# A change to a kernel

A Trainium2 kernel in raw Bass. Each change is traced through the code before it is run; then its result is given, and at the end why.

## The inputs

The reference program's inputs, by name, type and shape:

~~~text
x: float32 [6250, 128]
src: int32 [206250]
dst: int32 [206250]
edge_attr_2: float32 [206250, 2]
edge_attr_5: float32 [206250, 5]
edge_weight: float32 [206250]
L0_gnn_Wk: float32 [128, 128]
L0_gnn_bk: float32 [128]
L0_gnn_Wq: float32 [128, 128]
L0_gnn_bq: float32 [128]
L0_gnn_Wv: float32 [128, 128]
L0_gnn_bv: float32 [128]
L0_gnn_rel_att: float32 [8, 16]
L0_gnn_rel_msg: float32 [8, 16, 16]
L1_gnn_Wm1: float32 [128, 5]
L1_gnn_bm1: float32 [128]
L1_gnn_Wm2: float32 [128, 128]
L1_gnn_bm2: float32 [128]
L1_gnn_Wm3: float32 [128, 128]
L1_gnn_bm3: float32 [128]
L1_gnn_ln_g: float32 [256]
L1_gnn_ln_b: float32 [256]
L1_gnn_Wu1: float32 [214, 256]
L1_gnn_bu1: float32 [214]
L1_gnn_Wu2: float32 [172, 214]
L1_gnn_bu2: float32 [172]
L1_gnn_Wu3: float32 [128, 172]
L1_gnn_bu3: float32 [128]
L2_gnn_W_lin: float32 [128, 128]
L2_gnn_att: float32 [4, 32]
L2_gnn_W_eb: float32 [4, 1]
L2_gnn_bias: float32 [128]
L2_gnn_W_res: float32 [128, 128]
L3_gnn_weight: float32 [128, 4, 32]
L3_gnn_att_weight: float32 [4, 64]
L3_gnn_bias: float32 [128]
~~~

## The kernel

This version passes the check below. Parts that the changes do not touch are left out, as marked.

~~~python
from contextlib import ExitStack
import concourse.bass as bass
from concourse import mybir
ALU = mybir.AluOpType
ACT = mybir.ActivationFunctionType
F32 = mybir.dt.float32
I32 = mybir.dt.int32
BF16 = mybir.dt.bfloat16
AX = mybir.AxisListType
P = 128
N = 6250
E = 206250
D = 128
NB = -(-N // P) + 1
NBX = NB + 2
NP = NB * P
EC = -(-E // P)
EP = EC * P
RUNS = 4
RUN = EC // RUNS
assert RUN * RUNS == EC
ELAST = E - (P - 1) * EC
CH = 6
REC = 8
GROW = CH * REC
U = 4
SLAB = 512
SLABS = -(-(E // CH + 2 * NB + 4 * U) // SLAB)
NCMAX = SLABS * SLAB
LEAD = 3
MX = 6 * CH
# ... lines 32 to 37 left out
BIG = 1.0e30
FLOOR = -1.0e29
RESET = -2.0e29
HUGE = 3.0e38
EPS = 1e-5
U1, U2 = 214, 172
class Tick:
    def __init__(self, sem, by=1):
        self.sem, self.by, self.n = sem, by, 0
# ... lines 47 to 50 left out
def program(nc, dbg, x, src, dst, ea2, ea5, ew, w, out):
    ctx = ExitStack()
    with ctx:
        def sb(name, shape, dt=F32):
            return ctx.enter_context(nc.sbuf_tensor(name, shape, dt))
        def phase(stage, *args):
            with nc.cleanup_on_exit():
                stage(nc, t, s, *args)
        def dram(name, shape, dt=F32):
            return nc.dram_tensor(name, shape, dt, kind="Internal").ap()
# ... lines 61 to 95 left out
def prep(nc, t, s, dst, src, ew, ea2, ea5, x):
    with ExitStack() as ctx:
        def sb(name, shape, dt=F32):
            return ctx.enter_context(nc.sbuf_tensor(name, shape, dt))
        def sem(name):
            return nc.alloc_semaphore(name)
        W = EC + CH - 1
        Q = 52
        NQ = EC // Q
# ... lines 105 to 139 left out
        ps = ctx.enter_context(nc.psum_tensor("ps_prep", [P, 4, 512], F32))
# ... lines 141 to 151 left out
        def overlapped(a, width):
            return bass.AP(tensor=a.tensor, offset=0, ap=[[EC * width, P - 1], [1, W * width]])
        block = ctx.enter_context(nc.Block())
        @block.vector
        def _(v):
# ... lines 157 to 243 left out
        def _(p):
            nc.gpsimd.iota(fi[:], [[1, P]], base=0, channel_multiplier=0, allow_small_or_imprecise_dtypes=True).then_inc(iotas, 1)
            nc.gpsimd.iota(pi[:], [[1, 1]], base=0, channel_multiplier=1, allow_small_or_imprecise_dtypes=True).then_inc(iotas, 1)
            nc.gpsimd.iota(nval[:], [[P, NB]], base=0, channel_multiplier=1, allow_small_or_imprecise_dtypes=True).then_inc(iotas, 1)
            p.wait_ge(dst_out, 16)
            p.wait_ge(vec.sem, at["cii"])
            for b in range(NB):
                if b >= 4:
                    p.wait_ge(vec.sem, at["fine", b - 4])
                nc.gpsimd.indirect_dma_start(out=drow[:, b % 4, :], out_offset=None, in_=t["dstf"],
                                             in_offset=bass.IndirectOffsetOnAxis(ap=cii[:, b:b + 1], axis=0),
                                             ).then_inc(got_row[b % 4], 16)
            p.wait_ge(vec.sem, at["info"])
            p.wait_ge(x_in, 32)
            for b in range(NB):
                nc.gpsimd.indirect_dma_start(out=t["info"], out_offset=bass.IndirectOffsetOnAxis(ap=ranki[:, b:b + 1], axis=0),
                                             in_=info[:, b, :], in_offset=None).then_inc(sorted_out, 16)
        @block.tensor
        def _(pe):
            pe.wait_ge(vec.sem, at["dstr"])
            for r in range(RUNS):
                e = (r + 1) * RUN - 1
                mm = nc.tensor.matmul(ps[:, 0, r * P:(r + 1) * P], dstr[:, e:e + 1].to_broadcast([P, P]), s["ident"][:], start=True, stop=True)
            mat(mm)
            pe.wait_ge(vec.sem, at["ptr"])
            nc.tensor.matmul(ps[:, 1, 0:NB], sh1[:], ptr[:, 0:NB], start=True, stop=False)
            mat(nc.tensor.matmul(ps[:, 1, 0:NB], sh2[:], ptr[:, 1:NB + 1], start=False, stop=True))
            pe.wait_ge(vec.sem, at["cum", NB - 1])
            mat(nc.tensor.matmul(ps[:, 0, 0:P], oneb[:], cum[:, NB, :], start=True, stop=True))
            for g in range(-(-NB // 4)):
                if g >= 2:
                    pe.wait_ge(vec.sem, at["pre", g - 2])
                for j in range(min(4, NB - 4 * g)):
                    b = 4 * g + j
                    nc.tensor.matmul(ps[:, 2 + g % 2, j * P:(j + 1) * P], oneb[:], cum[:, b, :], start=True, stop=False)
                    last = nc.tensor.matmul(ps[:, 2 + g % 2, j * P:(j + 1) * P], ltri[:], oh[:, b, :], start=False, stop=True)
                mat(last)
        @block.scalar
        def _(a):
            a.wait_ge(ld_edge, 16 * 8)
            a.wait_ge(vec.sem, at["reduced"])
            for q in range(NQ):
                if q >= 2:
                    a.wait_ge(rows_out[q % 2], 16 * (q // 2))
                o = rowq[:, q % 2, :, :].rearrange("p e (j c) -> p e j c", c=REC)
                def span(tile, width, c, n):
                    return bass.AP(tensor=tile[:].tensor, offset=q * Q * width + c,
                                   ap=[[W * width, P], [width, Q], [width, CH], [1, n]])
                nc.scalar.activation(o[:, :, :, 0:1], span(srci, 1, 0, 1), ACT.Copy)
                nc.scalar.activation(o[:, :, :, 1:2], span(wgt, 1, 0, 1), ACT.Copy)
                nc.scalar.activation(o[:, :, :, 2:3], span(at2, 2, 0, 1), ACT.Copy)
                nc.scalar.activation(o[:, :, :, 3:8], span(at5, 5, 0, 5), ACT.Copy).then_inc(piece, 1)
        @block.sync
        def _(sp):
            sp.wait_ge(vec.sem, at["pad_dst"])
            sp.dma_start(dsti[0:P - 1, :], bass.AP(tensor=dst.tensor, offset=0, ap=[[EC, P - 1], [1, EC]])).then_inc(ld_dst, 16)
            sp.dma_start(dsti[P - 1:P, 0:ELAST], bass.AP(tensor=dst.tensor, offset=(P - 1) * EC, ap=[[ELAST, 1], [1, ELAST]])).then_inc(ld_dst, 16)
            sp.wait_ge(vec.sem, at["pads"])
            for a, tile, wd in ((src, srci[:], 1), (ew, wgt[:], 1), (ea2, at2[:].rearrange("p a b -> p (a b)"), 2),
                                (ea5, at5[:].rearrange("p a b -> p (a b)"), 5)):
                sp.dma_start(tile[0:P - 1, :], overlapped(a, wd)).then_inc(ld_edge, 16)
                sp.dma_start(tile[P - 1:P, 0:ELAST * wd], bass.AP(tensor=a.tensor, offset=(P - 1) * EC * wd, ap=[[ELAST * wd, 1], [1, ELAST * wd]])).then_inc(ld_edge, 16)
            sp.wait_ge(vec.sem, at["dstr"])
            sp.dma_start(t["dstf"].rearrange("(p r) e -> p (r e)", r=RUNS), dstr[:]).then_inc(dst_out, 16)
            whole = N // P
            sp.dma_start(info[:, 0:whole, 0:D], x[0:whole * P, :].rearrange("(b p) d -> p b d", p=P)).then_inc(x_in, 16)
            sp.dma_start(info[0:N - whole * P, whole, 0:D], x[whole * P:N, :]).then_inc(x_in, 16)
            recs = t["recs"].rearrange("(p e) w -> p e w", p=P)
            for q in range(NQ):
                sp.wait_ge(piece, q + 1)
                sp.dma_start(recs[:, q * Q:(q + 1) * Q, :], rowq[:, q % 2, :, :]).then_inc(rows_out[q % 2], 16)
            sp.wait_ge(sorted_out, 16 * NB)
            back = t["info"].rearrange("(b p) c -> p b c", p=P)
            sp.dma_start(infp[:], back[:, :, D:D + 4]).then_inc(info_in, 16)
            sp.dma_start(s["xp"][:, 0:NB, :], back[:, :, 0:D]).then_inc(info_in, 16)
            sp.wait_ge(info_in, 32)
            sp.wait_ge(rows_out[0], 16 * (-(-NQ // 2)))
            sp.wait_ge(rows_out[1], 16 * (NQ // 2))
def chunk_tables(nc, t, s):
    with ExitStack() as ctx:
        def sb(name, shape, dt=F32):
            return ctx.enter_context(nc.sbuf_tensor(name, shape, dt))
        def sem(name):
            return nc.alloc_semaphore(name)
# ... lines 328 to 338 left out
        after = sb("after", [NB, 1])
# ... lines 340 to 348 left out
        ps = ctx.enter_context(nc.psum_tensor("ps_tab", [P, 6, 512], F32))
# ... lines 350 to 358 left out
        at = {}
        block = ctx.enter_context(nc.Block())
        VS = 9
        @block.vector
# ... lines 363 to 413 left out
        def _(p):
            nc.gpsimd.iota(fi[:], [[1, SLAB]], base=0, channel_multiplier=0, allow_small_or_imprecise_dtypes=True).then_inc(iotas, 1)
            nc.gpsimd.iota(pi[:], [[1, 1]], base=0, channel_multiplier=1, allow_small_or_imprecise_dtypes=True).then_inc(iotas, 1)
            p.wait_ge(vec.sem, at["counts"])
            slabs = p.value_load(s["cnt"][0:1, 1:2], min_val=1, max_val=SLABS)
            p.wait_ge(slab_out, slabs * 32 + 16)
        @block.tensor
        def _(pe):
            mat(nc.tensor.transpose(ps[0:NB, 0, 0:P], s["ptrp"][:], s["ident"][:]))
            mat(nc.tensor.transpose(ps[0:NB, 1, 0:P], s["degp"][:], s["ident"][:]))
            pe.wait_ge(vec.sem, at["first_in"])
            nc.tensor.matmul(ps[0:NB, 2, 0:1], lowtri[:], nch[:], start=True, stop=True)
            mat(nc.tensor.matmul(ps[0:1, 3, 0:1], s["ones"][0:NB, 0:1], nch[:], start=True, stop=True))
            pe.wait_ge(vec.sem, at["counts"])
            slabs = pe.value_load(s["cnt"][0:1, 1:2], min_val=1, max_val=SLABS)
            with pe.Fori(0, slabs) as k:
                pe.wait_ge(slab_hot, k + 1)
                pe.wait_ge(slab_v, k * VS + 2)
                nc.tensor.matmul(ps[:, 0, :], ptrT[:], one[:], start=True, stop=False)
                nc.tensor.matmul(ps[:, 0, :], chs[:], jj[:], start=False, stop=True)
                nc.tensor.matmul(ps[:, 1, :], degT[:], one[:], start=True, stop=False)
                nc.tensor.matmul(ps[:, 1, :], mch[:], jj[:], start=False, stop=True)
                nc.tensor.matmul(ps[:, 2, :], s["ones"][0:NB, :], jj[:], start=True, stop=True)
                nc.tensor.matmul(ps[:, 3, :], pib[:], one[:], start=True, stop=True).then_inc(slab_mat, 1)
        @block.sync
        def _(sp):
            sp.wait_ge(vec.sem, at["counts"])
            sp.dma_start(t["blk"][:, 0:LEAD], lead[:, 0:LEAD]).then_inc(slab_out, 16)
            sp.wait_ge(slab_out, 16)
            slabs = sp.value_load(s["cnt"][0:1, 1:2], min_val=1, max_val=SLABS)
            with sp.Fori(0, slabs) as k:
                to_tab = sp.snap(k * (4 * SLAB))
                to_blk = sp.snap(k * SLAB + LEAD)
                sp.wait_ge(slab_ready, k + 1)
                sp.dma_start(t["tab"][:, bass.ds(to_tab, 4 * SLAB)], tab[:].rearrange("p c w -> p (c w)")).then_inc(slab_out, 16)
                sp.dma_start(t["blk"][:, bass.ds(to_blk, SLAB)], blk[:]).then_inc(slab_out, 16)
def row_stats(nc, v, st6, mv, done, width):
    def step(ins, n):
        ins.then_inc(done, 1)
        v.wait_ge(done, n)
# ... lines 454 to 461 left out
def project_rows(nc, t, s, layer, w):
    with ExitStack() as ctx:
        def sb(name, shape, dt=F32):
            return ctx.enter_context(nc.sbuf_tensor(f"{name}_{layer}", shape, dt))
        def sem(name):
            return nc.alloc_semaphore(f"{name}_{layer}")
# ... lines 468 to 477 left out
        RR = 5
        UN = 2 * RR
# ... lines 480 to 485 left out
        ps_t = ctx.enter_context(nc.psum_tensor(f"ps_t_{layer}", [P, 2, 512], F32))
        ps_r = ctx.enter_context(nc.psum_tensor(f"ps_r_{layer}", [P, 2, 512], F32))
        ps_w = ctx.enter_context(nc.psum_tensor(f"ps_w_{layer}", [P, 512], F32))
# ... lines 489 to 505 left out
        ld_n = [0]
        block = ctx.enter_context(nc.Block())
        @block.sync
        def _(sp):
# ... lines 510 to 512 left out
            def spread(a):
                return bass.AP(tensor=a.tensor, offset=0, ap=[[0, P], [1, D]])
# ... lines 515 to 569 left out
                do(nc.vector.tensor_scalar(rb[:, 0:heads], hmask[:], col[:, 0:1], 0.6, ALU.mult, ALU.mult), "w0")
                v.wait_ge(mat.sem, 1)
                do(nc.vector.tensor_copy(rhs[:, D:D + H2], ps_w[:, 0:H2]), "w1")
            else:
                do(nc.vector.tensor_scalar(rb[:, 0:heads], hmask[:], col[:, 0:1], None, ALU.mult))
                do(nc.vector.tensor_scalar(rb[:, heads:], hmask[:], col[:, 1:2], None, ALU.mult), "w0")
                v.wait_ge(mat.sem, 1)
                do(nc.vector.tensor_copy(rhs[:, D:D + 2 * H2], ps_w[:, 0:2 * H2]), "w1")
            if layer != 0:
                for u in range(RR):
                    do(nc.vector.memset(rows[:, u, 0:V2].rearrange("p (h k) -> p h k", h=H2)[:, :, K2:], 1.0))
            v.wait_ge(var_ok, 1)
            do(nc.vector.reciprocal(rstd[:], rstd[:]))
            def normalise(b, u):
                nc.vector.tensor_scalar(xn[:, u, :], s["xp"][:, bass.ds(b, 1), :].rearrange("p a b -> p (a b)"),
                                        mv[:, bass.ds(b, 1), 0:1].rearrange("p a b -> p (a b)"),
                                        rstd[:, bass.ds(b, 1)], ALU.subtract, ALU.mult).then_inc(xn_ready, 1)
            normalise(0, 0)
            normalise(1, 1)
            v.sem_inc(evacuated, 2)
            v.sem_inc(product, 2)
            with v.Fori(0, NB // UN) as i:
                for u in range(UN):
                    b = i * UN + u
                    m, q = u % 2, u % RR
                    v.wait_ge(turned, b + 1)
                    normalise(b + 2, m)
                    v.wait_ge(product, b + 3)
                    v.wait_ge(row_out[q], i * 32 + (16 if u < RR else 32))
                    r, pr = rows[:, q, :], ps_r[:, m, :]
                    nc.vector.tensor_copy(idx[:, q:q + 1], s["nid"][:, bass.ds(b, 1)])
                    if layer == 0:
                        nc.vector.tensor_tensor(r[:, 0:D + H0], pr[:, 0:D + H0], bias[:, 0:D + H0], ALU.add)
                        nc.vector.tensor_tensor(
                            r[:, D + H0:].rearrange("p (h k) -> p h k", h=H0)[:, :, 0:K0],
                            pr[:, D + H0:2 * D + H0].rearrange("p (h k) -> p h k", h=H0),
                            bias[:, D + H0:2 * D + H0].rearrange("p (h k) -> p h k", h=H0), ALU.add).then_inc(row_ready, 1)
                        nc.vector.tensor_tensor(s["tgt"][:, bass.ds(b, 1), :].rearrange("p a b -> p (a b)"),
                                                pr[:, 2 * D + H0:3 * D + H0], bias[:, 2 * D + H0:], ALU.add).then_inc(evacuated, 1)
                        continue
                    vals = r[:, 0:V2].rearrange("p (h k) -> p h k", h=H2)[:, :, 0:K2]
                    nc.vector.tensor_copy(vals, pr[:, 0:D].rearrange("p (h k) -> p h k", h=H2))
                    if layer == 2:
                        nc.vector.tensor_copy(r[:, V2:], pr[:, D:D + H2]).then_inc(row_ready, 1)
                        nc.vector.tensor_copy(s["tgt"][:, bass.ds(b, 1), :].rearrange("p a b -> p (a b)"), pr[:, 0:D])
                        nc.vector.tensor_copy(s["tsc"][:, bass.ds(b, 1), :].rearrange("p a b -> p (a b)"), pr[:, D:D + H2])
                        nc.vector.tensor_tensor(s["xp"][:, bass.ds(b, 1), :].rearrange("p a b -> p (a b)"),
                                                s["xp"][:, bass.ds(b, 1), :].rearrange("p a b -> p (a b)"),
                                                pr[:, D + H2:cols], ALU.add).then_inc(evacuated, 1)
                    else:
                        nc.vector.tensor_copy(r[:, V2:], pr[:, D + H2:D + 2 * H2]).then_inc(row_ready, 1)
                        nc.vector.tensor_copy(s["tsc"][:, bass.ds(b, 1), :].rearrange("p a b -> p (a b)"),
                                              pr[:, D:D + H2]).then_inc(evacuated, 1)
        @block.scalar
        def _(a):
            a.wait_ge(vec.sem, at["w0"])
            a.wait_ge(stats2, 6)
            nc.scalar.activation(rstd[:], mv[:, :, 1], ACT.Sqrt, bias=s["eps"][:, 0:1]).then_inc(var_ok, 1)
            with a.Fori(0, NB // UN) as i:
                for u in range(UN):
                    m = u % 2
                    a.wait_ge(turned, i * UN + u + 1)
                    a.wait_ge(product, i * UN + u + 1)
                    nc.scalar.activation(hT[:, m, :], ps_t[:, m, 0:P], ACT.Relu).then_inc(h_ready, 1)
        @block.tensor
        def _(pe):
            pe.wait_ge(vec.sem, at["w0"])
            if layer == 0:
                nc.tensor.matmul(ps_w[:, 0:H0], nat[:, 0, :], rb[:, 0:H0], start=True, stop=True)
                nc.tensor.matmul(ps_w[:, H0:D + H0], nat[:, 1, :], mix[:], start=True, stop=True)
                o = D + H0
                nc.tensor.matmul(ps_w[:, o:o + H0], col[:, 1:2].to_broadcast([P, P]), rb[:, 0:H0], start=True, stop=True)
                mat(nc.tensor.matmul(ps_w[:, o + H0:o + H0 + D], col[:, 2:3].to_broadcast([P, P]), mix[:], start=True, stop=True))
            elif layer == 2:
                mat(nc.tensor.matmul(ps_w[:, 0:H2], nat[:, 0, :], rb[:, 0:H2], start=True, stop=True))
            else:
                mat(nc.tensor.matmul(ps_w[:, 0:2 * H2], nat[:, 0, :], rb[:], start=True, stop=True))
            pe.wait_ge(vec.sem, at["w1"])
            def turn(b, u):
                pe.wait_ge(xn_ready, b + 1)
                nc.tensor.transpose(ps_t[:, u, 0:P], xn[:, u, :], s["ident"][:]).then_inc(turned, 1)
            turn(0, 0)
            turn(1, 1)
            with pe.Fori(0, NB // UN) as i:
                for u in range(UN):
                    b = i * UN + u
                    m = u % 2
                    pe.wait_ge(h_ready, b + 1)
                    pe.wait_ge(evacuated, b + 1)
                    nc.tensor.matmul(ps_r[:, m, 0:cols], hT[:, m, :], rhs[:], start=True, stop=True).then_inc(product, 1)
                    turn(b + 2, m)
        @block.gpsimd
        def _(p):
            nc.gpsimd.iota(hp[:], [[-hk, heads]], base=0, channel_multiplier=1, allow_small_or_imprecise_dtypes=True).then_inc(iotas, 1)
            for u in range(RR):
                p.dma_start(credit[:, 4 * u:4 * u + 4], t["info"][0:P, D:D + 4]).then_inc(row_out[u], 16)
            with p.Fori(0, NB // UN) as i:
                for u in range(UN):
                    q = u % RR
                    p.wait_ge(row_ready, i * UN + u + 1)
                    p.sem_inc(passed, 1)
                    nc.gpsimd.indirect_dma_start(out=t[f"row{layer}"], out_offset=bass.IndirectOffsetOnAxis(ap=idx[:, q:q + 1], axis=0),
                                                 in_=rows[:, q, :], in_offset=None).then_inc(row_out[q], 16)
            for q in range(RR):
                p.wait_ge(row_out[q], 16 + 16 * (NB // RR))
def block_numbers(nc, engine, t, i, n, first):
    _, values = nc.values_load_multi_w_load_instructions(
        t["blk"][0:1, bass.ds(i * U + (LEAD + first), n)], engines=(engine,), min_val=0, max_val=NB - 1,
        skip_runtime_bounds_check_because="the table was made on this chip from comparisons with the blocks' first chunks")
    return values
def flat(ap):
    return ap.rearrange("p a b -> p (a b)")
def edges_layer0(nc, t, s, w):
    with ExitStack() as ctx:
        def sb(name, shape, dt=F32):
            return ctx.enter_context(nc.sbuf_tensor(f"{name}_e0", shape, dt))
        def sem(name):
            return nc.alloc_semaphore(f"{name}_e0")
        R = 4
        assert R == U
        assert V0 == ROW2
        HID = CH * P
        tab = sb("tab", [P, R, 4], I32)
        rec = sb("rec", [P, R, GROW])
        meta = sb("meta", [P, R, 2 * CH], I32)
        lk = sb("lim_keep", [P, R, 2])
        vbias = sb("vbias", [P, R, CH])
        xm = sb("xm", [P, R, CH, 6])
        gat = sb("gathered", [P, R, CH + 1, ROW0])
        prod = sb("prod", [P, CH, H0, K0 + 2])
        att = sb("att", [P, CH + 2, H0])
        top = sb("top", [P, H0])
        dif = sb("dif", [P, R, CH + 1, H0])
        exps = sb("exps", [P, R, CH + 1, H0])
        wv = sb("wv", [P, CH + 1, V0])
        io = sb("slot_no", [P, CH])
        xT = sb("xT", [MX, R, P])
        h1 = sb("h1", [P, HID])
        h2 = sb("h2", [P, 2, HID])
        w1x = sb("w1x", [MX, CH, P])
        w2x = sb("w2x", [MX, CH, P])
        w2T = sb("w2T", [P, P])
        w3T = sb("w3T", [P, P])
        w1b = sb("w1b", [MX, P])
        w1n = sb("w1n", [P, CH, 6])
        b2r = sb("b2r", [1, P])
        vrow = sb("vrow", [1, MX])
        smask = sb("smask", [MX, CH])
        sio = sb("sio", [MX, CH])
        b2m = sb("b2m", [MX, P])
        last = s["acc"]
        msg = s["msg"]
        ps_x = ctx.enter_context(nc.psum_tensor("ps_x", [P, 512], F32))
        ps_1 = ctx.enter_context(nc.psum_tensor("ps_1", [P, 1024], F32))
        ps_2 = ctx.enter_context(nc.psum_tensor("ps_2", [P, 1024], F32))
        ps_3 = ctx.enter_context(nc.psum_tensor("ps_3", [P, 512], F32))
        tab_in = [sem(f"tab_in{u}") for u in range(R)]
        rec_in = [sem(f"rec_in{u}") for u in range(R)]
        rows_in = [sem(f"rows_in{u}") for u in range(R)]
        meta_out = [sem(f"meta_out{u}") for u in range(R)]
        passed = sem("passed")
        w_in, iotas, zeroed = sem("w_in"), sem("iotas"), sem("zeroed")
        vec, mat = Tick(sem("w_vec")), Tick(sem("w_mat"))
        idx_ready, valid_ready, masks_ready = sem("idx_ready"), sem("valid_ready"), sem("masks_ready")
        summed, leaky_done = sem("messages_summed"), sem("leaky_done")
        prods, logits, maxed, dif_ready = sem("prods"), sem("logits"), sem("maxed"), sem("dif_ready")
        weighted, acc_ready = sem("weighted"), sem("acc_ready")
        relu2_done, relu1_done, xT_ready, exps_ready, acc_kept = (sem(n) for n in (
            "relu2_done", "relu1_done", "xT_ready", "exps_ready", "acc_kept"))
        m3_done, m2_done, m1_done, x_turned = sem("m3_done"), sem("m2_done"), sem("m1_done"), sem("x_turned")
        at = {}
        block = ctx.enter_context(nc.Block())
        at["w_in"] = 16 * (2 * CH + 5)
        @block.vector
        def _(v):
            def do(ins, key=None):
                n = vec(ins)
                v.wait_ge(vec.sem, n)
                if key:
                    at[key] = n
            for tile in (ps_x, ps_1, ps_2, ps_3, h1, h2, xT, gat, att, top, exps, prod, lk, meta):
                do(nc.vector.memset(tile[:], 0.0))
            do(nc.vector.memset(last[:], 0.0))
            do(nc.vector.memset(msg[:], 0.0))
            do(nc.vector.memset(att[:, CH + 1, :], FLOOR))
            do(nc.vector.memset(w1n[:], 0.0))
            do(nc.vector.memset(vrow[:], 0.0))
            do(nc.vector.memset(vrow[:].rearrange("p (s c) -> p s c", c=6)[:, :, 5:6], 1.0), "cleared")
            v.wait_ge(iotas, 2)
            do(nc.vector.tensor_scalar(smask[:], sio[:], -0.5, None, ALU.is_gt))
            do(nc.vector.scalar_tensor_tensor(smask[:], sio[:], 5.5, smask[:], ALU.is_lt, ALU.mult))
            v.wait_ge(w_in, at["w_in"])
            do(nc.vector.tensor_scalar(w1n[:, 0:1, :].rearrange("p a b -> p (a b)"), w1n[:, 0:1, :].rearrange("p a b -> p (a b)"), 0.01, None, ALU.mult))
            for k in range(1, CH):
                do(nc.vector.tensor_copy(w1n[:, k, :], w1n[:, 0, :]), "w1n")
            for k in range(CH):
                do(nc.vector.tensor_scalar(w1x[:, k, :], w1b[:], smask[:, k:k + 1], None, ALU.mult))
            v.wait_ge(mat.sem, 1)
            do(nc.vector.tensor_copy(b2m[:], ps_3[0:MX, 0:P]))
            do(nc.vector.tensor_tensor(b2m[:], b2m[:], ps_3[0:MX, P:2 * P], ALU.add))
            for k in range(CH):
                do(nc.vector.tensor_scalar(w2x[:, k, :], b2m[:], smask[:, k:k + 1], None, ALU.mult))
            for ring, k in ((prods, 2), (weighted, 3), (m3_done, 1), (x_turned, 3), (relu2_done, 1), (exps_ready, 1),
                            (relu1_done, 1), (acc_kept, 1)):
                v.sem_inc(ring, k)
            at["weights"] = vec.n
            def masks(c, m, sums=None):
                r = rec[:, m, :].rearrange("p (s c) -> p s c", c=REC)
                left = tab[:].bitcast(F32)[:, m, 1:2]
                nc.vector.tensor_copy(meta[:, m, 0:CH], r[:, :, 0]).then_inc(idx_ready, 1)
                nc.vector.tensor_scalar(xm[:, m, :, 5], io[:], left, None, ALU.is_lt).then_inc(valid_ready, 1)
                nc.vector.tensor_copy(meta[:].bitcast(F32)[:, m, CH:2 * CH], r[:, :, 2])
                nc.vector.tensor_scalar(vbias[:, m, :], io[:], left, -BIG, ALU.is_ge, ALU.mult)
                if sums is not None:
                    v.wait_ge(summed, sums)
                nc.vector.tensor_copy(lk[:, m, :], tab[:].bitcast(F32)[:, m, 2:4])
                v.wait_ge(valid_ready, c + 1)
                nc.vector.tensor_tensor(xm[:, m, :, 0:5], r[:, :, 3:8], xm[:, m, :, 5:6].to_broadcast([P, CH, 5]),
                                        ALU.mult).then_inc(masks_ready, 1)
            v.wait_ge(rec_in[0], 16)
            masks(0, 0)
            iters = v.value_load(s["cnt"][0:1, 0:1], min_val=1, max_val=NCMAX // U - 2)
            with v.Fori(0, iters) as i:
                blks = block_numbers(nc, v.engine, t, i, U + 3, -3)
                for u in range(U):
                    c = i * U + u
                    m = (u + 1) % R
                    v.wait_ge(m3_done, c + 1)
                    mt = flat(msg[:, bass.ds(blks[u], 1), :])
                    nc.vector.scalar_tensor_tensor(mt, mt, lk[:, m, 1:2], ps_3[:, 0:P], ALU.mult, ALU.add).then_inc(summed, 1)
                    v.wait_ge(rec_in[m], i * 16 + (16 if u < R - 1 else 32))
                    v.wait_ge(meta_out[m], i * 16 + (16 if u < R - 1 else 32))
                    v.wait_ge(x_turned, c + 1)
                    masks(c + 1, m, c + 1)
                    v.wait_ge(relu2_done, c + 1)
                    hh = h2[:, u % 2, :]
                    nc.vector.scalar_tensor_tensor(hh, ps_2[:, 0:HID], 0.01, hh, ALU.mult, ALU.add).then_inc(leaky_done, 1)
                    v.wait_ge(rows_in[u], i * (16 * CH) + 16 * CH)
                    g = gat[:, u, 1:CH + 1, :]
                    k = g[:, :, 0:D].rearrange("p s (h k) -> p s h k", h=H0)
                    q = flat(s["tgt"][:, bass.ds(blks[u + 3], 1), :]).rearrange("p (h k) -> p h k", h=H0)
                    nc.vector.tensor_tensor(prod[:, :, :, 0:K0], k, q.unsqueeze(1).to_broadcast([P, CH, H0, K0]), ALU.mult)
                    ew = rec[:, u, :].rearrange("p (s c) -> p s c", c=REC)[:, :, 1:2]
                    nc.vector.tensor_tensor(prod[:, :, :, K0], g[:, :, D:D + H0], ew.to_broadcast([P, CH, H0]), ALU.mult)
                    nc.vector.tensor_copy(prod[:, :, :, K0 + 1], vbias[:, u, :].unsqueeze(2).to_broadcast([P, CH, H0])).then_inc(prods, 1)
                    nc.vector.tensor_scalar(att[:, 0, :], top[:], lk[:, u, 0:1], None, ALU.min)
                    v.wait_ge(prods, c + 3)
                    nc.vector.tensor_reduce(att[:, 1:CH + 1, :], prod[:], AX.X, ALU.add).then_inc(logits, 1)
                    v.wait_ge(logits, c + 1)
                    nc.vector.tensor_reduce(top[:], att[:].rearrange("p s h -> p h s"), AX.X, ALU.max).then_inc(maxed, 1)
                    v.wait_ge(maxed, c + 1)
                    nc.vector.tensor_tensor(dif[:, u, :, :], att[:, 0:CH + 1, :],
                                            top[:].unsqueeze(1).to_broadcast([P, CH + 1, H0]), ALU.subtract).then_inc(dif_ready, 1)
                    b = (u - 1) % R
                    v.wait_ge(exps_ready, c + 1)
                    vals = gat[:, b, :, D + H0:].rearrange("p s (h k) -> p s h k", h=H0)
                    nc.vector.tensor_tensor(wv[:].rearrange("p s (h k) -> p s h k", h=H0), vals,
                                            exps[:, b, :, :].unsqueeze(3).to_broadcast([P, CH + 1, H0, K0 + 1]),
                                            ALU.mult).then_inc(weighted, 1)
                    v.wait_ge(weighted, c + 4)
                    nc.vector.tensor_reduce(gat[:, u, 0, D + H0:], wv[:].rearrange("p s f -> p f s"), AX.X,
                                            ALU.add).then_inc(acc_ready, 1)
        @block.scalar
        def _(a):
            a.wait_ge(vec.sem, at["weights"])
            iters = a.value_load(s["cnt"][0:1, 0:1], min_val=1, max_val=NCMAX // U - 2)
            a.wait_ge(x_turned, 4)
            nc.scalar.activation(xT[:, 0, :], ps_x[0:MX, 0:P], ACT.Copy).then_inc(xT_ready, 1)
            with a.Fori(0, iters) as i:
                blks = block_numbers(nc, a.engine, t, i, U, -1)
                for u in range(U):
                    c = i * U + u
                    a.wait_ge(m2_done, c + 1)
                    nc.scalar.activation(h2[:, (u - 1) % 2, :], ps_2[:, 0:HID], ACT.Relu, scale=0.99).then_inc(relu2_done, 1)
                    a.wait_ge(m1_done, c + 1)
                    nc.scalar.activation(h1[:], ps_1[:, 0:HID], ACT.Relu, scale=0.99).then_inc(relu1_done, 1)
                    a.wait_ge(x_turned, c + 5)
                    nc.scalar.activation(xT[:, (u + 1) % R, :], ps_x[0:MX, 0:P], ACT.Copy).then_inc(xT_ready, 1)
                    a.wait_ge(dif_ready, c + 1)
                    nc.scalar.activation(exps[:, u, :, :], dif[:, u, :, :], ACT.Exp).then_inc(exps_ready, 1)
                    a.wait_ge(acc_ready, c + 1)
                    a.wait_ge(acc_kept, c + 1)
                    nc.scalar.activation(flat(last[:, bass.ds(blks[u], 1), :]), gat[:, u, 0, D + H0:], ACT.Copy).then_inc(acc_kept, 1)
        @block.tensor
        def _(pe):
            pe.wait_ge(vec.sem, at["w1n"])
            nc.tensor.matmul(ps_3[0:MX, 0:P], flat(w1n[:]), w2T[:], start=True, stop=True)
            mat(nc.tensor.matmul(ps_3[0:MX, P:2 * P], vrow[:], b2r[:], start=True, stop=True))
            pe.wait_ge(vec.sem, at["weights"])
            iters = pe.value_load(s["cnt"][0:1, 0:1], min_val=1, max_val=NCMAX // U - 2)
            def turn(m):
                nc.tensor.transpose(ps_x[0:MX, 0:P], flat(xm[:, m, :, :]), s["ident"][:]).then_inc(x_turned, 1)
            pe.wait_ge(masks_ready, 1)
            turn(0)
            with pe.Fori(0, iters) as i:
                for u in range(U):
                    c = i * U + u
                    pe.wait_ge(leaky_done, c + 1)
                    for k in range(CH):
                        mm = nc.tensor.matmul(ps_3[:, 0:P], w3T[:], h2[:, u % 2, k * P:(k + 1) * P],
                                              start=(k == 0), stop=(k == CH - 1))
                    mm.then_inc(m3_done, 1)
                    pe.wait_ge(relu1_done, c + 1)
                    xt = xT[:, (u - 1) % R, :]
                    for lo, hi in ((0, 4), (4, CH)):
                        nc.tensor.matmul(ps_2[:, lo * P:hi * P], w2T[:], h1[:, lo * P:hi * P], start=True, stop=False)
                        for k in range(lo, hi):
                            mm = nc.tensor.matmul(ps_2[:, k * P:(k + 1) * P], w2x[:, k, :], xt, start=False, stop=(k == hi - 1))
                    mm.then_inc(m2_done, 1)
                    pe.wait_ge(xT_ready, c + 1)
                    for k in range(CH):
                        mm = nc.tensor.matmul(ps_1[:, k * P:(k + 1) * P], w1x[:, k, :], xT[:, u, :], start=True, stop=True)
                    mm.then_inc(m1_done, 1)
                    turn((u + 1) % R)
        @block.gpsimd
        def _(p):
            nc.gpsimd.iota(io[:], [[1, CH]], base=0, channel_multiplier=0, allow_small_or_imprecise_dtypes=True).then_inc(iotas, 1)
            nc.gpsimd.iota(sio[:], [[-6, CH]], base=0, channel_multiplier=1, allow_small_or_imprecise_dtypes=True).then_inc(iotas, 1)
            def records(m):
                nc.gpsimd.indirect_dma_start(out=rec[:, m, :], out_offset=None, in_=t["recs"],
                                             in_offset=bass.IndirectOffsetOnAxis(ap=tab[:, m, 0:1], axis=0)).then_inc(rec_in[m], 16)
            iters = p.value_load(s["cnt"][0:1, 0:1], min_val=1, max_val=NCMAX // U - 2)
            p.wait_ge(vec.sem, at["cleared"])
            for m in range(2):
                p.wait_ge(tab_in[m], 16)
                records(m)
            with p.Fori(0, iters) as i:
                for u in range(U):
                    c = i * U + u
                    m = (u + 2) % R
                    p.wait_ge(tab_in[m], i * 16 + (16 if u < R - 2 else 32))
                    p.wait_ge(prods, c + 1)
                    p.sem_inc(passed, 1)
                    records(m)
                    p.wait_ge(idx_ready, c + 1)
                    p.wait_ge(weighted, c + 1)
                    p.sem_inc(passed, 1)
                    for k in range(CH):
                        nc.gpsimd.indirect_dma_start(out=gat[:, u, 1 + k, :], out_offset=None, in_=t["row0"],
                                                     in_offset=bass.IndirectOffsetOnAxis(ap=meta[:, u, k:k + 1], axis=0)).then_inc(rows_in[u], 16)
            for u in range(R):
                p.wait_ge(rec_in[u], iters * 16 + (16 if u < 2 else 0))
                p.wait_ge(tab_in[u], iters * 16 + 16)
                p.wait_ge(meta_out[u], iters * 16 + (32 if u <= 1 else 16))
            p.sem_inc(passed, 1)
        @block.sync
        def _(sp):
            n = 0
            sp.wait_ge(vec.sem, at["cleared"])
            for tile, a in ([(w1b[6 * k:6 * k + 5, :], w["L1_gnn_Wm1T"]) for k in range(CH)]
                            + [(w1b[6 * k + 5:6 * k + 6, :], w["L1_gnn_bm1"].rearrange("(a n) -> a n", a=1)) for k in range(CH)]
                            + [(w1n[:, 0, 0:5], w["L1_gnn_Wm1"]), (w1n[:, 0, 5:6], w["L1_gnn_bm1"].rearrange("(n a) -> n a", a=1)),
                               (w2T[:], w["L1_gnn_Wm2T"]), (w3T[:], w["L1_gnn_Wm3T"]),
                               (b2r[:], w["L1_gnn_bm2"].rearrange("(a n) -> a n", a=1))]):
                sp.dma_start(tile, a).then_inc(w_in, 16)
                n += 16
            assert n == at["w_in"]
            for m in range(R):
                sp.dma_start(t["meta"][NCMAX - 1], meta[:, m, :]).then_inc(meta_out[m], 16)
                sp.wait_ge(meta_out[m], 16)
                sp.dma_start(tab[:, m, :], t["tab"][:, 4 * m:4 * m + 4]).then_inc(tab_in[m], 16)
            iters = sp.value_load(s["cnt"][0:1, 0:1], min_val=1, max_val=NCMAX // U - 2)
            sp.wait_ge(masks_ready, 1)
            sp.dma_start(t["meta"][0], meta[:, 0, :]).then_inc(meta_out[0], 16)
            with sp.Fori(0, iters) as i:
                for u in range(U):
                    c = i * U + u
                    m = (u + 1) % R
                    ahead = sp.snap(c * 4 + 4 * U)
                    mine = sp.snap(c + 1)
                    sp.wait_ge(masks_ready, c + 2)
                    sp.dma_start(t["meta"][bass.ds(mine, 1)].rearrange("a p w -> p (a w)"), meta[:, m, :]).then_inc(meta_out[m], 16)
                    sp.dma_start(tab[:, u, :], t["tab"][:, bass.ds(ahead, 4)]).then_inc(tab_in[u], 16)
            behind = sp.snap(iters * U + 1)
            sp.wait_ge(summed, iters * U)
            sp.dma_start(t["meta"][bass.ds(behind, U - 1)].rearrange("a p w -> p a w"), meta[:, 1:U, :]).then_inc(meta_out[1], 16)
def node_mlp(nc, t, s, w):
    with ExitStack() as ctx:
        def sb(name, shape, dt=F32):
            return ctx.enter_context(nc.sbuf_tensor(f"{name}_n1", shape, dt))
        def sem(name):
            return nc.alloc_semaphore(f"{name}_n1")
        def psum(name, width):
            return ctx.enter_context(nc.psum_tensor(f"{name}_n1", [P, width], F32))
        G = 2
        STEPS = NB // G
        GP = G * P
        M1 = (P, U1 - P)
        M2 = (P, U2 - P)
        h, ag = s["tgt"], s["msg"]
        rden = sb("rden", [P, NB, H0])
        st6 = sb("st6", [P, 2, NB, 6])
        mv = sb("mv", [P, 2, NB, 2])
        rstd = sb("rstd", [P, NB])
        mean = sb("mean", [P, NB])
        half = sb("half_difference", [P, NB])
        stage = sb("msg_block", [P, 2, P])
        bm3 = sb("bm3", [P, D])
        bu3 = sb("bu3", [P, D])
        w1n = sb("wu1_natural", [P, 2, U1])
        w1 = sb("wu1", [P, 2, U1])
        w2 = sb("wu2", [P, 2, U2])
        w3 = sb("wu3", [P, 2, D])
        g = sb("ln_g", [P, 2])
        b = sb("ln_b", [P, 2])
        b1 = sb("b1", [P, 2])
        b2 = sb("b2", [P, 2])
        xn = sb("cat_norm", [P, G, 2, P])
        catT = sb("catT", [P, 2, GP])
        z1 = sb("z1", [P, 2, GP])
        z2 = sb("z2", [P, 2, GP])
        u1 = sb("u1", [P, 2, GP])
        u2 = sb("u2", [P, 2, GP])
        ps_t, ps_1, ps_2, ps_3, ps_m = psum("ps_t", 512), psum("ps_1", 512), psum("ps_2", 512), psum("ps_3", 512), psum("ps_m", 1024)
        ld = sem("w_in")
        vec, mat, sq = Tick(sem("vec")), Tick(sem("mat")), Tick(sem("sqrts"))
        row1, row2, row3 = sem("row1"), sem("row2"), sem("row3")
        bn1, bn2, normed, staged, turned, summed = (sem(n) for n in ("bn1", "bn2", "normed", "staged", "turned", "summed"))
        xn_ready, cat_turned, cat_ready = sem("xn_ready"), sem("cat_turned"), sem("cat_ready")
        z1_mm, z1_ready, u1_ready = sem("z1_mm"), sem("z1_ready"), sem("u1_ready")
        z2_mm, z2_ready, u2_ready = sem("z2_mm"), sem("z2_ready"), sem("u2_ready")
        out_mm, x_ready = sem("out_mm"), sem("x_ready")
        at = {}
        block = ctx.enter_context(nc.Block())
        def spread(a):
            return bass.AP(tensor=a.tensor, offset=0, ap=[[0, P], [1, D]])
        def column(a, o, n):
            return a.rearrange("(d a) -> d a", a=1)[o:o + n, :]
        loads = [(bm3[:], spread(w["L1_gnn_bm3"])), (bu3[:], spread(w["L1_gnn_bu3"]))]
        for k in range(2):
            lo = k * P
            loads += [(w1n[:, k, :], w["L1_gnn_Wu1T"][lo:lo + P, :]), (g[:, k:k + 1], column(w["L1_gnn_ln_g"], lo, P)),
                      (b[:, k:k + 1], column(w["L1_gnn_ln_b"], lo, P)),
                      (w2[0:M1[k], k, :], w["L1_gnn_Wu2T"][lo:lo + M1[k], :]),
                      (w3[0:M2[k], k, :], w["L1_gnn_Wu3T"][lo:lo + M2[k], :]),
                      (b1[0:M1[k], k:k + 1], column(w["L1_gnn_bu1"], lo, M1[k])),
                      (b2[0:M2[k], k:k + 1], column(w["L1_gnn_bu2"], lo, M2[k]))]
        def each_step(engine, step):
            for j in range(-1, 2):
                step(j)
            with engine.Fori(2, STEPS - 2) as j:
                step(j)
            for j in range(STEPS - 2, STEPS + 2):
                step(j)
        def has(j):
            return not isinstance(j, int) or 0 <= j < STEPS
        @block.sync
        def _(sp):
            for o, i in loads:
                sp.dma_start(o, i).then_inc(ld, 16)
        @block.vector
        def _(v):
            def do(ins, key=None):
                n = vec(ins)
                v.wait_ge(vec.sem, n)
                if key:
                    at[key] = n
            acc = s["acc"][:].rearrange("p b (h k) -> p b h k", h=H0)
            xs = s["xp"][:, 0:NB, :]
            do(nc.vector.tensor_scalar(rden[:], acc[:, :, :, K0], 1e-30, None, ALU.max))
            do(nc.vector.reciprocal(rden[:], rden[:]))
            do(nc.vector.tensor_tensor(acc[:, :, :, 0:K0], acc[:, :, :, 0:K0], rden[:].unsqueeze(3).to_broadcast([P, NB, H0, K0]), ALU.mult))
            xh = xs.rearrange("p b (h k) -> p b h k", h=H0)
            do(nc.vector.scalar_tensor_tensor(xh, acc[:, :, :, 0:K0], 0.0, xh, ALU.max, ALU.add))
            with v.Fori(0, NB // 10) as i:
                for u in range(10):
                    k = i * 10 + u
                    nc.vector.bn_stats(flat(st6[:, 0, bass.ds(k, 1), :]), flat(s["xp"][:, bass.ds(k, 1), :])).then_inc(bn1, 1)
            v.wait_ge(bn1, NB)
# ... lines 1039 to 1050 left out
            with v.Fori(0, NB // 10) as i:
                for u in range(10):
                    n, k = i * 10 + u, u % 2
                    v.wait_ge(turned, n + 3)
                    nc.vector.scalar_tensor_tensor(flat(ag[:, bass.ds(n, 1), :]), bm3[:], s["degp"][:, bass.ds(n, 1)],
                                                   ps_m[:, 512 * k:512 * k + P], ALU.mult, ALU.add).then_inc(summed, 1)
            v.wait_ge(summed, NB + 2)
            with v.Fori(0, NB // 10) as i:
                for u in range(10):
# ... lines 1060 to 1087 left out
            def step(j):
                if has(j - 2):
                    v.wait_ge(out_mm, j - 1)
                    for q in range(G):
                        n = (j - 2) * G + q
                        xb = flat(s["xp"][:, bass.ds(n, 1), :])
                        nc.vector.tensor_tensor(xb, xb, ps_3[:, q * P:(q + 1) * P], ALU.add).then_inc(x_ready, 1)
                if has(j - 1):
                    v.wait_ge(z2_ready, j)
# ... lines 1097 to 1111 left out
        def _(a):
# ... lines 1113 to 1123 left out
            def step(j):
                if has(j - 1):
                    a.wait_ge(z2_mm, j)
                    for k in range(2):
                        ins = nc.scalar.activation(z2[0:M2[k], k, :], ps_2[0:M2[k], k * GP:(k + 1) * GP], ACT.Identity, bias=b2[0:M2[k], k:k + 1])
                    ins.then_inc(z2_ready, 1)
                if has(j):
# ... lines 1131 to 1139 left out
        def _(pe):
            pe.sem_inc(summed, 2)
            with pe.Fori(0, NB // 10) as i:
                for u in range(10):
                    n, k = i * 10 + u, u % 2
                    pe.wait_ge(staged, n + 1)
                    pe.wait_ge(summed, n + 1)
                    nc.tensor.transpose(ps_m[:, 512 * k:512 * k + P], stage[:, k, :], s["ident"][:]).then_inc(turned, 1)
            pe.wait_ge(ld, 16 * len(loads))
            for m in range(2):
                for k in range(2):
                    mm = nc.tensor.matmul(ps_t[0:M1[m], m:m + 1], w1n[:, k, m * P:m * P + M1[m]], b[:, k:k + 1], start=(k == 0), stop=(k == 1))
            mat(mm)
            pe.wait_ge(vec.sem, at["b1"])
            def step(j):
                if has(j - 2):
                    pe.wait_ge(u2_ready, j - 1)
                    for q in range(G):
                        for k in range(2):
                            mm = nc.tensor.matmul(ps_3[:, q * P:(q + 1) * P], u2[0:M2[k], k, q * P:(q + 1) * P], w3[0:M2[k], k, :],
                                                  start=(k == 0), stop=(k == 1))
                    mm.then_inc(out_mm, 1)
                if has(j - 1):
                    pe.wait_ge(u1_ready, j)
                    for m in range(2):
                        for k in range(2):
                            mm = nc.tensor.matmul(ps_2[0:M2[m], m * GP:(m + 1) * GP], w2[0:M1[k], k, m * P:m * P + M2[m]], u1[0:M1[k], k, :],
                                                  start=(k == 0), stop=(k == 1))
                    mm.then_inc(z2_mm, 1)
                if has(j):
                    pe.wait_ge(cat_ready, j + 1)
                    for m in range(2):
                        for k in range(2):
                            mm = nc.tensor.matmul(ps_1[0:M1[m], m * GP:(m + 1) * GP], w1[:, k, m * P:m * P + M1[m]], catT[:, k, :],
                                                  start=(k == 0), stop=(k == 1))
                    mm.then_inc(z1_mm, 1)
                if has(j + 1):
                    pe.wait_ge(xn_ready, j + 2)
                    for q in range(G):
                        for k in range(2):
                            o = k * GP + q * P
                            mm = nc.tensor.transpose(ps_t[:, o:o + P], xn[:, q, k, :], s["ident"][:])
                    mm.then_inc(cat_turned, 1)
            each_step(pe, step)
def edge_attention(nc, t, s, layer, w, out):
    with ExitStack() as ctx:
        def sb(name, shape, dt=F32):
            return ctx.enter_context(nc.sbuf_tensor(f"{name}_e{layer}", shape, dt))
        def sem(name):
            return nc.alloc_semaphore(f"{name}_e{layer}")
        R = U
# ... lines 1191 to 1220 left out
        ps = ctx.enter_context(nc.psum_tensor(f"ps_e{layer}", [P, 512], F32))
        scattered, loop_abs, loop_exps = sem("scattered"), sem("loop_abs"), sem("loop_exps")
        at = {}
        block = ctx.enter_context(nc.Block())
        def spread(a, n):
            return bass.AP(tensor=a.tensor, offset=0, ap=[[0, P], [1, n]])
# ... lines 1227 to 1328 left out
        def _(a):
            if layer == 2:
                nc.scalar.activation(big[:], s["tgt"][:], ACT.Abs).then_inc(loop_abs, 1)
            a.wait_ge(vec.sem, at["start"])
            iters = a.value_load(s["cnt"][0:1, 0:1], min_val=1, max_val=NCMAX // U - 2)
            with a.Fori(0, iters) as i:
                blks = block_numbers(nc, a.engine, t, i, U, -1)
                for u in range(U):
                    c = i * U + u
                    if layer == 2:
                        a.wait_ge(z_ready, c + 1)
                        nc.scalar.activation(az[:], z[:], ACT.Abs).then_inc(abs_ready, 1)
                    a.wait_ge(slots_summed, c + 1)
                    nc.scalar.activation(gat[:, u, 0, 0:V2], ps[:, 0:V2], ACT.Copy).then_inc(acc_ready, 1)
                    a.wait_ge(acc_ready, c + 2)
                    a.wait_ge(acc_kept, c + 1)
                    nc.scalar.activation(flat(s["acc"][:, bass.ds(blks[u], 1), :]), gat[:, u, 0, :], ACT.Copy).then_inc(acc_kept, 1)
                    a.wait_ge(dif_ready, c + 1)
                    nc.scalar.activation(exps[:], dif[:], ACT.Exp).then_inc(exps_ready, 1)
            if layer == 2:
                a.wait_ge(vec.sem, at["merged"])
                nc.scalar.activation(e_sum[:], e_sum[:], ACT.Exp).then_inc(loop_exps, 1)
                nc.scalar.activation(e_loop[:], e_loop[:], ACT.Exp).then_inc(loop_exps, 1)
        @block.tensor
        def _(pe):
            pe.wait_ge(vec.sem, at["start"])
            iters = pe.value_load(s["cnt"][0:1, 0:1], min_val=1, max_val=NCMAX // U - 2)
            with pe.Fori(0, iters) as i:
                for u in range(U):
                    pe.wait_ge(weighted, i * U + u + 4)
                    for k in range(CH + 1):
                        mm = nc.tensor.matmul(ps[:, 0:V2], s["ident"][:], wv[:, k, :], start=(k == 0), stop=(k == CH))
                    mm.then_inc(slots_summed, 1)
        @block.gpsimd
        def _(p):
            nc.gpsimd.iota(io[:], [[1, CH]], base=0, channel_multiplier=0, allow_small_or_imprecise_dtypes=True).then_inc(iotas, 1)
            iters = p.value_load(s["cnt"][0:1, 0:1], min_val=1, max_val=NCMAX // U - 2)
            p.wait_ge(vec.sem, at["start"])
            with p.Fori(0, iters) as i:
                for u in range(U):
                    c = i * U + u
                    p.wait_ge(meta_in[u], i * 16 + 16)
                    p.wait_ge(weighted, c + 1)
                    p.sem_inc(passed, 1)
                    for k in range(CH):
                        nc.gpsimd.indirect_dma_start(out=gat[:, u, 1 + k, :], out_offset=None, in_=t[f"row{layer}"],
                                                     in_offset=bass.IndirectOffsetOnAxis(ap=meta[:, u, k:k + 1], axis=0)).then_inc(rows_in[u], 16)
            for u in range(R):
                p.wait_ge(tab_in[u], iters * 16 + 16)
                p.wait_ge(meta_in[u], iters * 16 + 16)
            p.sem_inc(passed, 1)
            if layer == 3:
                p.wait_ge(vec.sem, at["x"])
                for b in range(-(-N // P)):
                    n = min(P, N - b * P)
                    nc.gpsimd.indirect_dma_start(out=out, out_offset=bass.IndirectOffsetOnAxis(ap=s["nid"][0:n, b:b + 1], axis=0),
                                                 in_=s["xp"][0:n, b, :], in_offset=None).then_inc(scattered, 16)
                p.wait_ge(scattered, 16 * (-(-N // P)))
        @block.sync
        def _(sp):
            for o, i in loads:
                sp.dma_start(o, i).then_inc(w_in, 16)
            for u in range(R):
                sp.dma_start(tab[:, u, :], t["tab"][:, 4 * u:4 * u + 4]).then_inc(tab_in[u], 16)
                sp.dma_start(meta[:, u, :], t["meta"][u]).then_inc(meta_in[u], 16)
            iters = sp.value_load(s["cnt"][0:1, 0:1], min_val=1, max_val=NCMAX // U - 2)
            with sp.Fori(0, iters) as i:
                for u in range(U):
                    c = i * U + u
                    ahead = sp.snap(c * 4 + 4 * U)
                    mahead = sp.snap(c + U)
                    sp.wait_ge(logits, c * 2 + 2)
                    sp.dma_start(tab[:, u, :], t["tab"][:, bass.ds(ahead, 4)]).then_inc(tab_in[u], 16)
                    sp.dma_start(meta[:, u, :], t["meta"][bass.ds(mahead, 1)].rearrange("a p w -> p (a w)")).then_inc(meta_in[u], 16)
EDGES = ("x", "src", "dst", "edge_attr_2", "edge_attr_5", "edge_weight")
WEIGHTS = ("L0_gnn_Wk", "L0_gnn_bk", "L0_gnn_Wq", "L0_gnn_bq", "L0_gnn_Wv", "L0_gnn_bv", "L0_gnn_rel_att", "L0_gnn_rel_msg",
# ... lines 1405 to 1408 left out
TURNED = ("L0_gnn_Wk", "L0_gnn_Wq", "L1_gnn_Wm1", "L1_gnn_Wm2", "L1_gnn_Wm3", "L1_gnn_Wu1", "L1_gnn_Wu2", "L1_gnn_Wu3",
          "L2_gnn_W_lin", "L2_gnn_W_res")
def kernel(**inputs):
# ... lines 1412 to 1420 left out
    aps = {name: nc.dram_tensor(f"in_{name}", a.shape, _mybir.dt.from_np(a.dtype), kind="ExternalInput").ap()
           for name, a in arrays.items()}
    out = nc.dram_tensor("out_x", [N, D], F32, kind="ExternalOutput").ap()
# ... lines 1424 to 1428 left out
~~~

## The check

Each version is built for the chip and then run in the instruction-level simulator with its race detector on. The run must end, and the outputs must be finite and agree with the reference within bounds. A version can fail by a data race, a semaphore race, a deadlock, NaN or inf, wrong values, a read of memory that it has not written, or a refusal by the build. The simulator fills memory that was never written with NaN and refuses most reads of bytes that still belong to an earlier tile.

## Change 1, to the kernel above

~~~diff
--- before.py
+++ after.py
@@ -794,6 +794,9 @@
                 for u in range(U):
                     c = i * U + u
                     m = (u + 1) % R
+                    v.wait_ge(relu2_done, c + 1)
+                    hh = h2[:, u % 2, :]
+                    nc.vector.scalar_tensor_tensor(hh, ps_2[:, 0:HID], 0.01, hh, ALU.mult, ALU.add).then_inc(leaky_done, 1)
                     v.wait_ge(m3_done, c + 1)
                     mt = flat(msg[:, bass.ds(blks[u], 1), :])
                     nc.vector.scalar_tensor_tensor(mt, mt, lk[:, m, 1:2], ps_3[:, 0:P], ALU.mult, ALU.add).then_inc(summed, 1)
@@ -801,9 +804,6 @@
                     v.wait_ge(meta_out[m], i * 16 + (16 if u < R - 1 else 32))
                     v.wait_ge(x_turned, c + 1)
                     masks(c + 1, m, c + 1)
-                    v.wait_ge(relu2_done, c + 1)
-                    hh = h2[:, u % 2, :]
-                    nc.vector.scalar_tensor_tensor(hh, ps_2[:, 0:HID], 0.01, hh, ALU.mult, ALU.add).then_inc(leaky_done, 1)
                     v.wait_ge(rows_in[u], i * (16 * CH) + 16 * CH)
                     g = gat[:, u, 1:CH + 1, :]
                     k = g[:, :, 0:D].rearrange("p s (h k) -> p s h k", h=H0)
@@ -880,6 +880,7 @@
                     for k in range(CH):
                         mm = nc.tensor.matmul(ps_1[:, k * P:(k + 1) * P], w1x[:, k, :], xT[:, u, :], start=True, stop=True)
                     mm.then_inc(m1_done, 1)
+                    pe.wait_ge(masks_ready, c + 2)
                     turn((u + 1) % R)
         @block.gpsimd
         def _(p):
~~~

### Trace

1. The hunks, in order.
 - Vector, first hunk: the wait on `relu2_done`, the `hh` slice and the leaky `scalar_tensor_tensor` (reads `ps_2` and `h2[:, u % 2]`, writes `h2`, increments `leaky_done`) now stand at the top of the body, before the wait on `m3_done`.
 - Vector, second hunk: the same three lines are removed from after `masks(c + 1, m, c + 1)`.
 - Tensor: `pe.wait_ge(masks_ready, c + 2)` is added before `turn((u + 1) % R)`, which reads `xm` and writes `ps_x`.

2. Operands of the moved leaky step. Its inputs are `ps_2[:, 0:HID]` in PSUM and `hh` in SBUF, and its output is `hh`. Only one tensor input is in PSUM, and the instruction is unchanged. At c=0, `ps_2` and `h2` hold the setup zeros, and `relu2_done` is preset to 1, so the wait for 1 passes. At c=1 the wait for 2 is met by ScalarE's trip 0, which wrote `h2[:, (0 - 1) % 2]` = `h2[:, 1]`, the slot read at u=1. At the loop's last u=3 the slot is again 1, written by ScalarE at u=2. The sources are right.

3. Does PE overwrite `ps_2` during the leaky read? PE writes `ps_2` in trip c only after `pe.wait_ge(leaky_done, c + 1)`. That increment comes from the leaky read itself, so `ps_2` is protected. Does ScalarE overwrite `h2`? In trip c it writes the other slot, after `m2_done >= c + 1`; the count c+1 comes from PE trip c-1. PE's earlier m3 read of that slot, in trip c-1, was issued before that m2, and matmuls complete in program order. This closes.

4. What did `leaky_done` carry before the change? Vector order in trip c was: the `ps_3` read (`summed` c+1), then `masks(c+1)`, then leaky. A PE that saw `leaky_done >= c + 1` therefore also followed the masks and the `ps_3` read; `masks` even held `v.wait_ge(summed, sums)` with sums = c+1. Two orders rode on that one semaphore: `xm` ready for `turn`, and `ps_3` free for m3.

5. The `xm` order. `turn((u + 1) % R)` in trip c needs masks(c+1), which raises `masks_ready` to c+2: masks(0) gives 1, masks(1) gives 2. The added wait asks for 2 at c=0, 6 at c=4 and iters*4+1 in the last trip, and each is supplied. `masks` waits on `valid_ready` before the instruction that increments `masks_ready`, so column 5 of `xm` is complete too. This part is replaced correctly.

6. Can the new wait form a cycle? At c=0 vector's masks(1) needs `m3_done >= 1` (preset 1), `rec_in[1] >= 16`, `meta_out[1] >= 16` and `x_turned >= 1` (preset 3 plus `turn(0)`). None of these needs PE trip 0's turn. In a general trip masks(c+1) needs `m3_done` c+1, from PE trip c-1, and `x_turned` c+1, long satisfied. The leaky of trip c+1 needs `relu2_done` c+2 from ScalarE trip c, which needs `m2_done` c+1, preceding the wait. No cycle appears.

7. The `ps_3` order. Who now stops PE's m3 of trip c from writing while vector still reads the previous sum? PE writes:
 `pe.wait_ge(leaky_done, c + 1)` then six `matmul(ps_3[:, 0:P], w3T[:], ...)`, the first with `start=True`.
 Vector reads: `v.wait_ge(m3_done, c + 1)` then `scalar_tensor_tensor(mt, mt, lk[:, m, 1:2], ps_3[:, 0:P], ...).then_inc(summed, 1)`.
 At c=0, `leaky_done` becomes 1 when the moved leaky completes. PE is then released into `ps_3`. Vector's wait for `m3_done >= 1` is already met by the preset, so its read of `ps_3` starts at the same time. At c=5, `leaky_done` 6 releases PE to write m3(5), while vector reads the m3(4) result after `m3_done >= 6`. Both touch the same bank and all four quadrants.

8. Does another PE wait cover it? Up to its m3, PE in trip c has passed `leaky_done` c+1 and, from the previous trip, `relu1_done` c, `xT_ready` c and the new `masks_ready` c+1. `masks_ready` c+1 follows only `summed` c, the read of trip c-1. PE never waits on `summed`; its waiters are vector's `masks` and SyncE's tail. The new masks wait stands after the m3 writes, so it orders the read of trip c only before m3 of trip c+1. The gap stays open in every trip.

9. Consequences. The Trainium skill's PSUM page says that two engines on one bank and quadrant at once raise a collision and that colliding reads return wrong data. If PE gets ahead, the sum takes the following chunk's messages in place of its own, a wrong value. The unordered access pair comes first.

10. Remaining places. `lk` is still rewritten after `v.wait_ge(summed, sums)`. `rec`, `meta` and `gat` keep their waits. No allocation changes.

11. Forecast: the `xm` dependence was restored by the added wait, but the `ps_3` write-after-read dependence was lost. It is unordered from trip 0 on every schedule, with both engines released by the same leaky completion. A data race on `ps_3` is expected first, ahead of wrong values.

Verdict before the run: it fails with a data race (chance of passing: 3 in 100).

### Result

The version failed with a data race.

~~~text
PsumBankConflict: PSUM bank conflict (core 0): PE WRITE(ps_3) and the earlier DVE READ(ps_3) both use PSUM bank 5, partitions 0-31, and nothing orders them: the earlier instruction is DVE instruction #759 and engine PE is only synchronized with DVE instructions through #758.
Prior Instruction I-2685 : DVE TensorScalarPtr out=[dt.float32@msg_set:R[DVE_tmp_2683][[6400, 128], [1, 128]]] in=[dt.float32@msg_set:R[DVE_tmp_2683][[6400, 128], [1, 128]], dt.float32@lim_keep_e0_set+3:[[8, 128], [1, 1]], dt.float32@ps_3_set:[[512, 128], [1, 128]]] op0=AluOpType.mult reverse0=False op1=AluOpType.add reverse1=False apply_transpose=False is_tensor_scalar_addr=False is_scalar_tensor_tensor=True is_tensor_tensor_scan=False negate_second_output=False  update:S[messages_summed_e0]++1
Current Instruction I-3013 :  PE Matmult wait:S[leaky_done_e0]>=R[PE_tmp_3010] out=[dt.float32@ps_3_set:[[512, 128], [1, 128]]] in=[dt.float32@h2_e0_set:[[1536, 128], [1, 128]], dt.float32@w3T_e0_set:[[128, 128], [1, 128]]] start_tensor_calc=True stop_tensor_calc=False tile_size=(128, 128) tile_position=(0, 0) 
~~~

## Trying a fix

Step 7 found this: DVE instruction #759 (I-2685) is its `ps_3` read, and I-3013, waiting on `leaky_done_e0`, is PE's first m3 matmul. PE knows DVE only through #758. PE needs its own wait on `summed` before m3.

~~~diff
--- before.py
+++ after.py
@@ -866,4 +866,5 @@
                     c = i * U + u
                     pe.wait_ge(leaky_done, c + 1)
+                    pe.wait_ge(summed, c + 1)
                     for k in range(CH):
                         mm = nc.tensor.matmul(ps_3[:, 0:P], w3T[:], h2[:, u % 2, k * P:(k + 1) * P],
~~~

The read of trip c raises `summed` to c+1, so PE cannot write `ps_3` before it. That read needs only leaky step c and m3 of trip c-1, so no cycle arises; at c=0 the preset of `m3_done` serves it. The next `summed` increment follows m3 of trip c, hence the wait, so no semaphore race is expected. The remaining risk is another order that rode on `leaky_done`; none shows in the printed lines. Chance of passing: 92 in 100.

The patched version passed the check.

The run confirms the count and the place of the added wait, in the simulator; the patched version was not run on a chip. The patch cures the fault. Vector's early leaky step and its `masks(c + 1)` off PE's path to m3 are kept. What it gives up is any overlap of m3's writes in trip c with vector's `ps_3` read of that trip, which one shared `ps_3` region cannot allow. No other place to mend shows.

## Why change 1 failed

The rule comes from the Trainium skill's PSUM page: accesses by two engines to one bank and quadrant must be ordered, since the hardware does not arbitrate. Before the change, the leaky increment came after the read and after the wait on `summed` in `masks`, so PE's one wait covered the read too. A chip would be exposed too (not run).

The trace in hindsight. The forecast was right. Steps 4, 7 and 8 decided it, and they hold: the order carried by `leaky_done`, the unordered `ps_3` pair, and the search for another PE wait.

Step 3 is false where it says "the count c+1 comes from PE trip c-1". `m2_done` has no preset, so count c+1 comes from PE trip c. Its conclusion on `h2` still holds, because m3 of trip c-1 precedes that m2.

The other semaphore counts recompute correctly: 2, 6 and iters*4+1 for `masks_ready`, and 6 for `m3_done` at c=5. The patched version keeps the `masks_ready` wait before `turn` unchanged and passes, which agrees with steps 5 and 6. No deciding step rested on left-out lines.

To carry over. When an increment is moved earlier on its engine, list every access that used to precede it and that the waiting engine relied on. Here one semaphore ordered `xm`, `ps_2`, `h2` and the read of `ps_3`, and a replacement wait placed after the `ps_3` writes restored only the first of the two orders that the move had broken.
